# A change to a kernel

A Trainium2 kernel in raw Bass. Each change is traced through the code before it is run; then its result is given, and at the end why.

## The inputs

The reference program's inputs, by name, type and shape:

~~~text
x: float32 [4, 512, 512]
ctx_1024: float32 [4, 512, 256]
fside_BxSx2_0: float32 [4, 512, 2]
L0_attn_Wq: float32 [512, 512]
L0_attn_Wk: float32 [512, 512]
L0_attn_Wv: float32 [512, 512]
L0_attn_Wbeta: float32 [16, 512]
L0_attn_Wg1: float32 [32, 512]
L0_attn_Wg2: float32 [512, 32]
L0_attn_g_norm: float32 [512]
L0_attn_Wo: float32 [512, 512]
L0_xattn_in_proj_w: float32 [512, 256]
L0_xattn_conv_w: float32 [512, 1, 4]
L0_xattn_conv_b: float32 [512]
L0_xattn_x_proj_w: float32 [48, 512]
L0_xattn_dt_proj_w: float32 [512, 16]
L0_xattn_dt_proj_b: float32 [512]
L0_xattn_A_log: float32 [512, 16]
L0_xattn_D: float32 [512]
L0_ffn_up_weight: float32 [2048, 512]
L0_ffn_down_weight: float32 [512, 2048]
L0_ffn_up_scale: float32 [2048]
L0_ffn_down_scale: float32 [512]
L0_ffn_output_scale: float32 [1]
L1_attn_w_qkv: float32 [512, 1536]
L1_attn_b_qkv: float32 [1536]
L1_attn_pool_q: float32 [4, 512]
L1_attn_w_lm_qkv: float32 [512, 1536]
L1_attn_b_lm_qkv: float32 [1536]
L1_attn_w_lm_out: float32 [512, 512]
L1_attn_b_lm_out: float32 [512]
L1_attn_w_l2t_q: float32 [512, 512]
L1_attn_b_l2t_q: float32 [512]
L1_attn_w_l2t_out: float32 [512, 512]
L1_attn_b_l2t_out: float32 [512]
L1_attn_w_lm_kv: float32 [512, 1024]
L1_attn_b_lm_kv: float32 [1024]
L1_attn_w_out: float32 [512, 512]
L1_attn_b_out: float32 [512]
L1_attn_w_gate: float32 [512, 32]
L1_attn_b_gate: float32 [32]
L1_xattn_Wq: float32 [512, 512]
L1_xattn_Wkv: float32 [256, 1024]
L1_xattn_Wout: float32 [512, 512]
L1_xattn_bout: float32 [512]
L1_ffn_w1: float32 [1408, 512]
L1_ffn_w2: float32 [1408, 512]
L1_ffn_w3: float32 [512, 1408]
~~~

## The kernel

This version passes the check below. Parts that the changes do not touch are left out, as marked.

~~~python
from contextlib import ExitStack
import numpy as np
import concourse.bass as bass
from concourse import mybir
F32 = mybir.dt.float32
BF16 = mybir.dt.bfloat16
ALU = mybir.AluOpType
ACT = mybir.ActivationFunctionType
AX = mybir.AxisListType
P = 128
B, L, D = 4, 512, 512
T = L // P
C = D // P
# ... lines 14 to 16 left out
class Signals:
    def __init__(self, nc, ctx, stages, per, unrolled):
        self.nc, self.ctx, self.stages, self.per, self.unrolled = nc, ctx, stages, per, unrolled
        self.sems, self.risen, self.slots, self.bases, self.by_pool_dma = {}, {}, {}, {}, set()
        self.total = {}
        begun = {}
        for stage in stages:
            names = [name for name in per if name.startswith(stage + "_") and ":" not in name]
            for name in names:
                self.bases[name] = begun.get(per[name + ":slot"], 0)
            for name in names:
                begun[per[name + ":slot"]] = self.bases[name] + per[name + ":total"]
    def slot(self, name):
        if name not in self.slots:
            stage = name.split("_")[0]
            self.slots[name] = self.per.get(name + ":slot", sum(n.startswith(stage + "_") for n in self.slots))
        return self.slots[name]
    def __getitem__(self, name):
        slot = self.slot(name)
        if slot not in self.sems:
            self.sems[slot] = self.ctx.enter_context(self.nc.semaphore(f"signal{slot}"))
        self.risen.setdefault(name, 0)
        return self.sems[slot]
    def base(self, name):
        return self.bases.get(name, 0)
class Engine:
    def __init__(self, e, name, signals):
        self.e, self.name, self.s, self.b = e, name, signals, 0
    def at(self, name, k=None):
        per = self.s.per.get(name, 1)
        k = per if k is None else k
        return self.s[name], self.b * per + (self.s.base(name) + k)
    def on(self, name, turn, k=None):
        per = self.s.per.get(name, 1)
        return self.s[name], self.s.base(name) + turn * per + (per if k is None else k)
    def at_all(self, name):
        return self.s[name], self.s.base(name) + self.s.per.get(name, 1)
    def at_last_turn(self, name):
        return self.at(name, 0)
    def up(self, name, by=1):
        sem = self.s[name]
        self.s.risen[name] += by
        self.s.total[name] = self.s.total.get(name, 0) + by * (1 if isinstance(self.b, int) else B)
        if self.name == "pool" and by == 16:
            self.s.by_pool_dma.add(name)
        return sem, by
    def up_step(self, stage):
        return self.up(f"{stage}_{self.name}_step")
    def at_step(self, stage):
        name = f"{stage}_{self.name}_step"
        if stage in self.s.unrolled:
            return self.s[name], self.s.base(name) + self.s.risen[name]
        return self.at(name, self.s.risen[name])
class Ring:
    def __init__(self, stage, ps, first, count, plan, width=1):
        self.stage, self.ps, self.first, self.count, self.width = stage, ps, first, count, width
        self.index, self.by, per = {}, [], {}
        for i, (name, eng) in enumerate(plan):
            per[eng] = per.get(eng, 0) + 1
            self.index[name] = i
            self.by.append((eng, per[eng]))
        self.per = per
    def bank(self, name):
        at = self.first + self.index[name] % self.count * self.width
        return self.ps[:, at, :] if self.width == 1 else self.ps[:, at:at + self.width, :]
    def at_free(self, pe, name):
        i = self.index[name]
        if i >= self.count:
            eng, k = self.by[i - self.count]
        else:
            last = max(j for j in range(len(self.by)) if j % self.count == i)
            eng, k = self.by[last][0], 0
        return pe.at(f"{self.stage}_emptied_by_{eng}", k)
    def at_filled(self, eng, name):
        return eng.at(f"{self.stage}_filled", self.index[name] + 1)
    def at_emptied(self, eng, name):
        by, k = self.by[self.index[name]]
        return eng.at(f"{self.stage}_emptied_by_{by}", k)
    def at_all_emptied(self, pe):
        return [pe.at(f"{self.stage}_emptied_by_{eng}", k) for eng, k in self.per.items()]
    def fill(self, pe, name):
        rise = pe.up(f"{self.stage}_filled")
        assert pe.s.risen[f"{self.stage}_filled"] == self.index[name] + 1, name
        return rise
    def empty(self, eng, name):
        rise = eng.up(f"{self.stage}_emptied_by_{eng.name}")
        assert (eng.name, eng.s.risen[f"{self.stage}_emptied_by_{eng.name}"]) == self.by[self.index[name]], name
        return rise
class Arena:
    def __init__(self, tensor, start=0):
        self.t, self.at = tensor, start
    def __call__(self, *shape, dt=F32):
        n = int(np.prod(shape))
        words = n if dt == F32 else (n + 1) // 2
        v = self.t[:, self.at:self.at + words]
        self.at += words
        assert self.at <= self.t.shape[1], self.at
        if dt != F32:
            v = v.bitcast(dt)
        if len(shape) > 1:
            names = "abcdef"[:len(shape)]
# ... lines 118 to 123 stand in the diff
    shape[axis] = n
    return a.broadcast_to(shape)
def load_weight(eng, name, dst, src):
    eng.e.dma_start(dst, src.rearrange("(c p) n -> p c n", p=P)).then_inc(*eng.up(name, 16))
# ... lines 128 to 141 left out
def pe_project(pe, ring, name, lhsT, rhs, chunks, n=BANK, first=None):
# ... lines 143 to 150 left out
def pe_narrow(pe, ring, name, xT, w, n):
    pe.e.wait_ge(*ring.at_free(pe, name))
    ps = ring.bank(name)
    for k in range(C):
        for t in range(T):
            ins = pe.e.matmul(ps[32 * t:32 * t + n, :P], w[:, k, :], xT[:, k, t * P:(t + 1) * P],
# ... lines 157 to 164 stand in the diff
        self.rstd = carve(T)
    def dve_tile(self, dve, r, t):
        dve.e.bn_stats(self.stats[:, t, :], r[:, t, :]).then_inc(*dve.up(f"{self.stage}_stats"))
    def dve_finish(self, dve, r, out):
        self.dve_moments(dve)
        self.dve_scale(dve, r, out)
    def dve_moments(self, dve):
        s = self.stage
        dve.e.wait_ge(*dve.at(f"{s}_stats"))
        dve.e.tensor_copy(self.rstd, self.stats[:, :, 0])
        for t in range(T):
            ins = dve.e.bn_aggr(self.mv[:, t, :], self.stats[:, t, :])
            if t < T - 1:
                ins.then_inc(*dve.up(f"{s}_aggregated"))
        ins.then_inc(*dve.up_step(s))
        dve.e.wait_ge(*dve.at_step(s))
        dve.e.wait_ge(*dve.at(f"{s}_aggregated"))
        dve.e.tensor_scalar(self.std, self.mv[:, :, 1], LN_EPS, None, ALU.add).then_inc(*dve.up(f"{s}_var"))
    def dve_scale(self, dve, r, out):
        s = self.stage
        dve.e.wait_ge(*dve.at(f"{s}_std"))
        dve.e.reciprocal(self.rstd, self.std).then_inc(*dve.up_step(s))
        dve.e.wait_ge(*dve.at_step(s))
        for t in range(T):
            dve.e.tensor_scalar(out[:, t, :], r[:, t, :], self.mv[:, t, 0:1],
                                         self.rstd[:, t:t + 1], ALU.subtract, ALU.mult).then_inc(*dve.up(f"{s}_normed"))
    def act_sqrt(self, act):
        act.e.wait_ge(*act.at(f"{self.stage}_var"))
        act.e.activation(self.std, self.std, ACT.Sqrt).then_inc(*act.up(f"{self.stage}_std"))
def sp_load_x(sp, stage, x, src):
    sp.e.wait_ge(*sp.at_last_turn(f"{stage}_stored"))
# ... lines 196 to 200 left out
def sp_load_residual(sp, stage, xr, src):
    sp.e.wait_ge(*sp.at_last_turn(f"{stage}_stored"))
    sp.e.wait_ge(*sp.at_all(f"{stage}_weights"))
    sp.e.dma_start(xr, src[sp.b].rearrange("(t p) d -> p t d", p=P)).then_inc(*sp.up(f"{stage}_residual", 16))
def sp_store_x(sp, stage, dst, out):
# ... lines 206 to 215 stand in the diff
        assert dead[0] <= self.next.early_from and self.next.early_end <= dead[1], (dead, self.next.early_from, self.next.early_end)
        for at in reads:
            sp.e.wait_ge(*at)
        sp.e.wait_ge(*sp.on(f"{self.name}_stored", b))
# ... lines 220 to 230 left out
class Delta(Stage):
# ... lines 232 to 236 left out
    H, HD = 16, 32
# ... lines 238 to 241 left out
    STEPS = T * NQ
    def __init__(self, io, carve, ps, x_in, x_out):
        s = self
        s.io, s.x_in, s.x_out, s.ps = io, x_in, x_out, ps
        W = s.E * P
# ... lines 247 to 258 stand in the diff
        s.K = carve(2, T, W)
        s.ss, s.oss = carve(T, 8), carve(T, 8)
        s.KT, s.KZ = carve(s.E, L), carve(s.E, s.G, L)
        s.QT = carve(2, s.E, L)
        s.mb, s.A = carve(s.N, s.Q), carve(s.N, s.Q)
# ... lines 264 to 267 left out
        s.bk, s.bv, s.xv = carve(T, W), carve(T, W), carve(T, W)
# ... lines 269 to 273 left out
        s.norm = Norm("delta", carve)
        s.ring = Ring("delta", ps, 0, 6, list(s.plan()))
# ... lines 276 to 611 left out
        for at in range(8):
# ... lines 613 to 651 left out
    def act_tokens(self, act, b):
# ... lines 653 to 662 left out
        e.activation(s.beta.rearrange("p t h -> p (t h)"), R.bank(("beta", b))[:, :T * s.H], ACT.Sigmoid).then_inc(*R.empty(act, ("beta", b)))
# ... lines 664 to 821 left out
        at = lambda v, c: v.rearrange("p (t h) j -> p t h j", t=T)[:, :, c * s.G:(c + 1) * s.G, :]
# ... lines 823 to 833 left out
    def dve_beta_v(self, dve, n, h):
# ... lines 835 to 840 left out
        dve.e.tensor_tensor(w(s.bv[:, 2 * h:2 * h + 2]), w(ps), spread(s.beta[:, 2 * h:2 * h + 2, s.heads(n)], 3, s.HD), ALU.mult).then_inc(*R.empty(dve, ("V", n, h)))
# ... lines 842 to 897 left out
    def dve_residual(self, dve, b):
        s, R = self, self.ring
        x = s.x[:, b % 2]
        for t in range(T):
# ... lines 902 to 904 left out
            s.norm.dve_tile(dve, x, t)
        dve.b = b
        s.norm.dve_moments(dve)
        dve.b = 0
class Scan(Stage):
    name, pool_works, unrolled = "scan", True, True
# ... lines 911 to 916 left out
    SLOTS, HS = 9, 6
# ... lines 918 to 926 left out
    def __init__(self, io, carve, ps, x_in, x_out):
        s = self
        s.io, s.x_in, s.x_out, s.ps = io, x_in, x_out, ps
        s.pad, s.early_from = s.K - 1, carve.at
        s.wi, s.ctx, s.wk = carve(s.CC, D), carve(s.CC, s.pad + L), carve(s.K, s.CC, len(s.PE_CONV) * P)
        s.up = carve(len(s.POOL_CONV), s.pad + L)
        s.taps = carve(s.K, L)
        s.dead = (s.early_from, carve.at)
# ... lines 935 to 949 stand in the diff
                yield c, g, c * self.G + g, (b * C + c) * self.G + g
    def soft(self, what, b, k):
        s = self
        own = (s.FIRST_SOFT[what].get(k, []) if b == 0 else []) + s.OWN_SOFT[what].get(k, [])
        return [(b, c) for c in own] + ([(b + 1, c) for c in s.NEXT_SOFT[what].get(k, [])] if b + 1 < B else [])
# ... lines 955 to 966 left out
    def sp_before(self, sp):
        s = self
        sp.e.wait_ge(*sp.at_all("scan_wdt_zero"))
        sp.e.dma_start(s.wdt[:s.R, :], s.io["B_dtT"]).then_inc(*sp.up("scan_late", 16))
    def pool_before(self, pool):
        s = self
        pool.e.memset(s.wdt, 0.0).then_inc(*pool.up("scan_wdt_zero"))
# ... lines 974 to 976 left out
        for c in range(C):
            pool.e.tensor_tensor(s.diag[:, c, :], s.ident, s.Dp[:, c:c + 1].to_broadcast([P, P]), ALU.mult).then_inc(*pool.up("scan_diag"))
# ... lines 979 to 992 left out
        sp.b = b
# ... lines 994 to 996 left out
    def pe_in(self, pe, b, c, half=None):
# ... lines 998 to 1009 left out
        else:
            at = P * s.PE_CONV.index(c)
# ... lines 1012 to 1030 left out
    def pool_tap(self, pool, b, c, k):
        s, e = self, pool.e
        pool.b = b
        if k == 0:
# ... lines 1035 to 1037 left out
            pool.e.wait_ge(*pool.at("scan_pool_conv", s.POOL_CONV.index(c)))
        e.tensor_tensor(s.taps[:, k], s.up[:, c, k:k + L], s.cw[:, c, k:k + 1].to_broadcast([P, L]), ALU.mult).then_inc(*pool.up_step("scan"))
    def pool_add_tap(self, pool, b, c, k):
        s, e = self, pool.e
        pool.b = b
        pool.e.wait_ge(*pool.at_step("scan"))
# ... lines 1044 to 1047 left out
        else:
            ins.then_inc(*pool.up_step("scan"))
    def act_u(self, act, b):
# ... lines 1051 to 1056 left out
        for c in range(C):
            if c in s.POOL_CONV:
                act.e.wait_ge(*act.at("scan_pool_conv", s.POOL_CONV.index(c) + 1))
# ... lines 1060 to 1081 left out
        sp.b = b
        sp.e.wait_ge(*sp.at("scan_xd"))
        sp.e.dma_start(s.io["d_bc"][b].rearrange("a n l -> (a n) l"), s.xd[s.R:s.R + 2 * s.N, :]).then_inc(*sp.up("scan_bc_kept", 16))
    def sp_rows(self, sp, b, g):
        s = self
        sp.b = b
# ... lines 1088 to 1096 left out
        sp.e.dma_start(s.bc[:, turn % s.SLOTS], src).then_inc(*sp.up(f"scan_rows{g}", 16))
    def pe_dt(self, pe, b, c):
# ... lines 1099 to 1106 left out
        pe.e.matmul(s.soft_bank(b, c), s.wdt[:32, c * P:(c + 1) * P], s.xd[:32, :], start=True, stop=True).then_inc(*pe.up("scan_raw"))
# ... lines 1108 to 1131 left out
    def act_ln(self, act, b, c):
# ... lines 1133 to 1136 left out
        act.e.activation(s.lw[:, c % 2], s.w[:, c % 2], ACT.Ln).then_inc(*act.up("scan_ln"))
    def dve_log(self, dve, b, c):
# ... lines 1139 to 1141 left out
        e.scalar_tensor_tensor(s.lw[:, c % 2], s.w[:, c % 2], 1.0, s.lw[:, c % 2], ALU.is_gt, ALU.mult).then_inc(*dve.up("scan_log"))
    def pool_dt(self, pool, b, c):
# ... lines 1144 to 1147 left out
        pool.e.tensor_tensor(s.dt[:, b % 2, c], s.v[:, c % 2], s.lw[:, c % 2], ALU.add).then_inc(*pool.up("scan_dt"))
# ... lines 1149 to 1154 left out
    def dve_drive(self, dve, b, c, g):
# ... lines 1156 to 1165 left out
        dve.e.tensor_tensor(s.h[:, i % s.HS].rearrange("p (w l) -> p w l", w=s.W), spread(s.ps[:, s.DTU, :], 1, s.W), s.bc[:, turn % s.SLOTS, 0], ALU.mult).then_inc(*dve.up("scan_driven"))
# ... lines 1167 to 1188 left out
    def pool_weigh(self, pool, b, c, g):
# ... lines 1190 to 1194 left out
        pool.e.tensor_tensor(h, h, s.bc[:, turn % s.SLOTS, 1], ALU.mult).then_inc(*pool.up("scan_hC"))
# ... lines 1196 to 1213 left out
        sp.b = b
# ... lines 1215 to 1220 left out
    def act_gate(self, act, b):
# ... lines 1222 to 1225 left out
        act.e.activation(s.sz, s.x[:, b % 2], ACT.Silu).then_inc(*act.up("scan_gate"))
    def dve_gated(self, dve, b, c):
# ... lines 1228 to 1231 left out
        dve.e.tensor_tensor(s.u[:, b % 2, c, :], s.ps[:, s.Y, :], s.sz[:, c, :], ALU.mult).then_inc(*dve.up("scan_yz"))
    def pe_turned(self, pe, b, t):
# ... lines 1234 to 1236 left out
        pe.e.wait_ge(*pe.at("scan_r", t) if b < B - 1 else pe.at("scan_scanned"))
# ... lines 1238 to 1244 left out
    def dve_residual(self, dve, b, t):
# ... lines 1246 to 1249 left out
        dve.e.tensor_tensor(x, x, s.ps[:, s.TAIL if b < B - 1 else t, :], ALU.add).then_inc(*dve.up("scan_r"))
        dve.e.wait_ge(*dve.at("scan_r", t + 1))
# ... lines 1252 to 1262 left out
    def dve_shift(self, dve, b):
        s, norm = self, self.norm
        dve.b = b
        dve.e.wait_ge(*dve.at("scan_std"))
        dve.e.reciprocal(norm.rstd, norm.std).then_inc(*dve.up_step("scan"))
        dve.e.wait_ge(*dve.at_step("scan"))
        dve.e.scalar_tensor_tensor(s.shift, norm.mv[:, :, 0], -1.0, norm.rstd, ALU.mult, ALU.mult).then_inc(*dve.up("scan_shift"))
    def act_normed(self, act, b, t):
# ... lines 1271 to 1274 left out
        act.e.activation(x, x, ACT.Identity, bias=s.shift[:, t:t + 1], scale=s.norm.rstd[:, t:t + 1]).then_inc(*act.up("scan_normed"))
    def sp_store(self, sp, b):
        s = self
        sp.b = b
# ... lines 1279 to 1424 left out
class SignFFN(Stage):
# ... lines 1426 to 1433 left out
    def __init__(self, io, carve, ps, x_in, x_out):
        s = self
        s.io, s.x_in, s.x_out = io, x_in, x_out
        s.early_from = carve.at
        s.up = carve(C, s.F, dt=BF16)
# ... lines 1439 to 1445 stand in the diff
        s.xp = [carve(C, L, dt=BF16) for _ in range(3)]
        s.rest = carve(2, L)
        s.h, s.hr, s.ys = carve(2, L), carve(2, L), carve(2, L)
        s.hp = [carve(s.FC, L, dt=BF16) for _ in range(3)]
        s.wq = carve(s.WF, dt=BF16)
        s.wsum, s.wmean, s.winv, s.wdeq = carve(4), carve(4), carve(4), carve(4)
        s.norm = Norm("sign", carve)
        s.ring = Ring("sign", ps, 0, 8, list(s.plan()))
# ... lines 1454 to 1564 left out
    def act_all(self, act):
        s, e, R = self, act.e, self.ring
        for b in range(B):
            for m in range(s.FC):
                if m == 0 and b:
                    act.b = b - 1
                    s.norm.act_sqrt(act)
# ... lines 1572 to 1579 left out
        s.norm.act_sqrt(act)
# ... lines 1581 to 1611 left out
    def dve_y(self, dve, b, t):
# ... lines 1613 to 1625 left out
        s.norm.dve_tile(dve, s.x[:, b % 2], t)
# ... lines 1627 to 1641 left out
    def dve_all(self, dve):
# ... lines 1643 to 1645 left out
        for b in range(B):
            for m in range(s.FC):
                if m == 0 and b:
                    dve.b = b - 1
                    s.norm.dve_scale(dve, s.x[:, dve.b % 2], s.x[:, dve.b % 2])
# ... lines 1651 to 1669 left out
            s.norm.dve_moments(dve)
            dve.b = 0
        dve.b = B - 1
        s.norm.dve_scale(dve, s.x[:, dve.b % 2], s.x[:, dve.b % 2])
        dve.b = 0
class Landmark(Stage):
    name, pool_works, unrolled = "landmark", True, True
    H, DH, M, S = 32, 16, 4, 64
    NB = L // S
    NL = NB * M
    HC = P // DH
    EPS = 1e-9
    N, NG = C * T, 2 * T
    SLOTS = 3
# ... lines 1684 to 1698 left out
            "landmark_dve_step", "landmark_pool_step")
    BY_ITEM = ("landmark_kz", "landmark_p", "landmark_factor", "landmark_scaled")
    BY_GLOBAL = ("landmark_g_exp", "landmark_g_factor", "landmark_g_scaled")
    BY_TURNED = ("landmark_swapped0", "landmark_swapped1", "landmark_cos", "landmark_sin", "landmark_rot")
# ... lines 1703 to 1710 stand in the diff
        s.wk, s.wq, s.cos, s.sin = carve(C, D), carve(C, D), carve(L), carve(L)
# ... lines 1712 to 1724 stand in the diff
        s.lp, s.l2z = carve(2, D), carve(C, s.NB, s.HC, s.M)
        s.cs, s.cT, s.cmx, s.rows, s.rowsg = carve(2, D), carve(4, P), carve(s.H), carve(2, P), carve(P)
        s.sc, s.p, s.pT = carve(2, D), carve(3, D), carve(2, 4, P)
        s.masks = s.sc[:, 1, :T * s.NL].rearrange("p (t n) -> p t n", t=T)
        s.gate, s.rgate, s.rungated = carve(T, s.H), carve(2, T, s.H), carve(2, T, s.H)
        s.ls, s.gs = carve(3, s.HC), carve(3, 16)
        s.mx = carve(2, 16)
        s.lmT, s.sm = carve(C, s.NL), carve(C, s.NL)
        s.PQ = carve(C, s.HC, s.M)
        s.norm = Norm("landmark", carve)
        s.steps = list(s.schedule())
        s.ring = Ring("landmark", ps, 0, 7, [e for step in s.steps for e in s.entries(*step)])
# ... lines 1737 to 1744 left out
    def schedule(self):
        s = self
        fronts = lambda table, k, b: [(what, b, i) for what, i in table.get(k, [])] if b < B else []
# ... lines 1748 to 1779 left out
        elif chain in ("pool_v", "read_v", "ls"):
# ... lines 1781 to 1795 left out
    def matrix(self, pe, name, b):
        s = self
        i = s.use[name, b]
        pe.e.wait_ge(*pe.on(f"landmark_w{i % s.SLOTS}", 0, 16 * (i // s.SLOTS + 1)))
        return s.w[:, i % s.SLOTS]
# ... lines 1801 to 1817 left out
    def sp_late(self, sp):
        s, io = self, self.io
        for dst, src in ((s.bg, io["D_bg"]), (s.bv, io["D_bqkv"][2 * D:])):
            sp.e.dma_start(dst, src.partition_broadcast(P)).then_inc(*sp.up("landmark_late", 16))
        for dst, src in ((s.blk, "D_blk"), (s.blo, "D_blo"), (s.bl2o, "D_bl2o"), (s.bgk, "D_bgk"), (s.gm32, "c_group32"),
                         (s.sc[:, 0, :s.S], "c_local"), (s.masks, "c_global"), (s.valid, "c_valid0"), (s.pair, "c_pair")):
            sp.e.dma_start(dst, io[src]).then_inc(*sp.up("landmark_late", 16))
        sp.e.dma_start(s.m_lm[:s.NL], io["c_landmark"]).then_inc(*sp.up("landmark_late", 16))
        for dst, src in ((s.blv, io["D_blm"][2 * D:]), (s.bgv, io["D_bkv"][D:]), (s.bo, io["D_bo"])):
# ... lines 1827 to 1834 left out
    def sp_matrix(self, sp):
        s, i = self, self.loaded
        if i >= s.SLOTS:
            sp.e.wait_ge(*s.ring.at_filled(sp, s.last_read(*s.uses[i - s.SLOTS][:2])))
        source, part = s.MATRICES[s.uses[i][0]]
        load_weight(sp, f"landmark_w{i % s.SLOTS}", s.w[:, i % s.SLOTS], s.io[source][:, part * D:(part + 1) * D])
        s.loaded = i + 1
    def sp_vv(self, sp, b):
# ... lines 1843 to 1846 left out
        for half in range(2):
            for b2 in range(2):
                sp.e.dma_start(s.VV[64 * half:64 * half + 64].rearrange("p (t b) d -> p t b d", b=2)[:, :, b2, :],
# ... lines 1850 to 1901 left out
    def pool_g_scale(self, pool, b, i):
# ... lines 1903 to 1905 left out
        pool.e.tensor_tensor(p, p, spread(s.gs[:, i % 3], 2, s.NL), ALU.mult).then_inc(*pool.up("landmark_g_scaled"))
# ... lines 1907 to 1922 left out
    def pool_pairs(self, pool, b, i):
# ... lines 1924 to 1929 left out
        pool.e.tensor_tensor(v, v, spread(s.pair, 1, 16), ALU.mult).then_inc(*pool.up("landmark_vv"))
    def pool_all(self, pool):
        s = self
        turned = []
        for phase, b, k, chain, front in s.steps:
# ... lines 1935 to 1948 left out
            if phase == "local" and k == 13:
                pool.e.wait_ge(*pool.on("landmark_residual", b))
                for t in range(T):
                    pool.e.tensor_tensor(s.x[:, t], s.x[:, t], s.bo, ALU.add).then_inc(*pool.up("landmark_biased"))
# ... lines 1953 to 2001 left out
    def pe_small_turned(self, pe, name, b):
# ... lines 2003 to 2005 left out
        e.transpose(R.bank((name, b))[:, :P], s.rows[:, s.SMALL.index(name) % 2, :], s.ident).then_inc(*R.fill(pe, (name, b)))
# ... lines 2007 to 2035 left out
        elif step in ("pool_T", "read_T"):
# ... lines 2037 to 2041 left out
        elif step in ("pool_v", "read_v"):
            s.pe_pool_values(pe, step, b)
            return
        elif step in s.SMALL:
# ... lines 2046 to 2056 left out
        elif step in ("lv", "gv"):
# ... lines 2058 to 2197 left out
    def act_front(self, act, what, b, i):
# ... lines 2199 to 2208 left out
        elif what == "r":
# ... lines 2210 to 2215 left out
            e.activation(s.raw[:, j % 2], R.bank(name), ACT.Identity, bias=(s.bq, s.bk)[w][:, c:c + 1], scale=(s.DH ** -0.5, 1.0)[w]).then_inc(*R.empty(act, name))
    def act_landmarks(self, act, step, b):
# ... lines 2218 to 2222 left out
        elif step in ("pool_T", "read_T"):
            act.e.wait_ge(*R.at_filled(act, name))
            e.activation(s.cT.rearrange("p a n -> p (a n)"), R.bank(name), ACT.Copy).then_inc(*R.empty(act, name))
        elif step == "ls":
            act.e.wait_ge(*act.on("landmark_ls_shifted", b))
            e.activation(s.lp[:s.NL], s.lp[:s.NL], ACT.Exp).then_inc(*act.up("landmark_lp_exp"))
        elif step == "lpT":
            act.e.wait_ge(*R.at_filled(act, name))
            e.activation(s.cT.rearrange("p a n -> p (a n)")[:, :8 * s.NL], R.bank(name)[:, :8 * s.NL], ACT.Copy).then_inc(*R.empty(act, name))
        elif step == "loT":
            act.e.wait_ge(*R.at_filled(act, name))
            e.activation(s.sm, R.bank(name)[:, :C * s.NL].rearrange("p (c n) -> p c n", c=C), ACT.Copy).then_inc(*R.empty(act, name))
# ... lines 2235 to 2261 left out
    def act_out(self, act, b, c):
# ... lines 2263 to 2267 left out
        act.e.activation(s.lT[:, c], s.ro.bank(name), ACT.Copy).then_inc(*s.ro.empty(act, name))
# ... lines 2269 to 2322 left out
    def dve_front(self, dve, what, b, i):
# ... lines 2324 to 2328 left out
        elif what == "gate":
            dve.e.wait_ge(*R.at_filled(dve, name))
            e.tensor_tensor(s.gate, R.bank(name)[:, :T * s.H].rearrange("p (t h) -> p t h", t=T), spread(s.bg, 1, T), ALU.add).then_inc(*R.empty(dve, name))
        elif what == "v":
# ... lines 2333 to 2336 left out
            e.tensor_tensor(s.v[:, b % 2, i, :], R.bank(name), s.bv, ALU.add).then_inc(*R.empty(dve, name))
# ... lines 2338 to 2353 left out
    def dve_pool(self, dve, step, b):
        s, e, R, st, w = self, dve.e, self.ring, "landmark", step[:4]
        dve.e.wait_ge(*R.at_filled(dve, (step, b)))
        s.dve_shift(dve, s.cs[:, 0, :], R.bank((step, b)), None, s.cmx[:, :s.NB], s.NB, s.S).then_inc(*R.empty(dve, (step, b)))
    def dve_pool_weights(self, dve, step, b):
# ... lines 2359 to 2361 left out
        e.tensor_reduce(s.cmx[:, :s.NB], blocks(s.cs[:, 0, :]), AX.X, ALU.add).then_inc(*dve.up_step(st))
        dve.e.wait_ge(*dve.at_step(st))
        e.reciprocal(s.cmx[:, :s.NB], s.cmx[:, :s.NB]).then_inc(*dve.up_step(st))
        dve.e.wait_ge(*dve.at_step(st))
        e.tensor_tensor(blocks(s.cs[:, 0, :]), blocks(s.cs[:, 0, :]), spread(s.cmx[:, :s.NB], 2, s.S), ALU.mult).then_inc(*dve.up(f"landmark_{w}_weights"))
# ... lines 2367 to 2381 left out
    def dve_rows(self, dve, name, b):
# ... lines 2383 to 2385 left out
        dve.e.tensor_copy(s.rows[:, s.SMALL.index(name) % 2, :], R.bank(rows)[:, :P]).then_inc(*R.empty(dve, rows))
    def dve_landmark_k(self, dve, name, ps, bias):
        s, e, R, st = self, dve.e, self.ring, "landmark"
        kT = s.cs[:, 0, :C * s.NL].rearrange("p (c n) -> p c n", c=C)
        e.tensor_tensor(kT, ps, spread(bias, 2, s.NL), ALU.add).then_inc(*R.empty(dve, name))
        dve.e.wait_ge(*R.at_emptied(dve, name))
        for c in range(C):
            e.tensor_tensor(s.kz[:, c], spread(kT[:, c, :], 1, s.HC), spread(s.bm16, 2, s.NL), ALU.mult).then_inc(*dve.up_step(st) if c < C - 1 else dve.up("landmark_kz2"))
    def dve_small(self, dve, step, b):
# ... lines 2395 to 2400 left out
        elif step in ("lq", "l2q"):
            e.scalar_tensor_tensor(s.sm, ps, s.DH ** -0.5, spread(s.blq if step == "lq" else s.bl2q, 2, s.NL), ALU.mult, ALU.add).then_inc(*R.empty(dve, name))
            if step == "l2q":
                dve.e.wait_ge(*R.at_emptied(dve, name))
                for c in range(C):
                    e.tensor_tensor(s.l2z[:, c], spread(s.sm[:, c, :].rearrange("p (n m) -> p n m", m=s.M), 2, s.HC),
                                    spread(spread(s.bm16, 1, s.NB), 3, s.M), ALU.mult).then_inc(*dve.up("landmark_l2z"))
        else:
            e.tensor_tensor(s.lmT, s.lmT, ps, ALU.add).then_inc(*R.empty(dve, name))
            dve.e.wait_ge(*R.at_emptied(dve, name))
            e.tensor_tensor(s.lmT, s.lmT, spread(s.blo if step == "lout" else s.bl2o, 2, s.NL), ALU.add).then_inc(*dve.up("landmark_lm"))
# ... lines 2412 to 2417 left out
    def dve_landmarks(self, dve, step, b):
# ... lines 2419 to 2423 left out
        elif step in ("pool_T", "read_T"):
# ... lines 2425 to 2430 left out
        elif step in s.SMALL:
            s.dve_rows(dve, step, b)
        elif step in ("lv", "gv"):
            dve.e.wait_ge(*R.at_filled(dve, name))
            values = s.cs[:, 1, :]
            e.tensor_tensor(values, R.bank(name), s.blv if step == "lv" else s.bgv, ALU.add).then_inc(*R.empty(dve, name))
            dve.e.wait_ge(*R.at_emptied(dve, name))
            if step == "lv":
                e.tensor_tensor(s.vz, values.rearrange("p (g h d) -> p g h d", g=8, h=4), spread(spread(s.gm32, 1, 8), 3, s.DH), ALU.mult).then_inc(*dve.up("landmark_vz"))
            else:
                if b == 0:
                    dve.e.wait_ge(*dve.at_all("landmark_vzp_zero"))
                for h in range(2):
                    e.tensor_tensor(s.vzp.rearrange("p (c a) g j d -> p c a g j d", a=2)[:, :, h, h],
                                    values.rearrange("p (c a j d) -> p c a j d", c=C, a=2, j=4)[:, :, h],
                                    spread(spread(s.gm32, 1, C), 3, s.DH), ALU.mult).then_inc(*dve.up("landmark_vz"))
        elif step == "ls":
            for i in range(2):
                dve.e.wait_ge(*R.at_filled(dve, ("ls", b, i)))
                e.tensor_tensor(s.lp[:s.NL, i, :].rearrange("p (h n) -> p h n", n=s.NL), R.bank(("ls", b, i))[:s.NL].rearrange("p (h n) -> p h n", n=s.NL),
                                spread(s.m_lm[:s.NL], 1, 16), ALU.add).then_inc(*R.empty(dve, ("ls", b, i)))
            dve.e.wait_ge(*R.at_emptied(dve, ("ls", b, 1)))
            s.dve_shift(dve, lp, lp, None, cmx, s.H, s.NL).then_inc(*dve.up("landmark_ls_shifted"))
        elif step == "lpT":
            dve.e.wait_ge(*dve.on("landmark_lp_exp", b))
            e.tensor_reduce(cmx, lp.rearrange("p (h n) -> p h n", h=s.H), AX.X, ALU.add).then_inc(*dve.up_step(st))
# ... lines 2457 to 2461 left out
        elif step == "lo":
            dve.e.wait_ge(*R.at_filled(dve, name))
            e.tensor_tensor(s.cs[:s.NL, 0, :].rearrange("p (h d) -> p h d", h=s.H), R.bank(name)[:s.NL].rearrange("p (h d) -> p h d", h=s.H),
                            spread(cmx, 2, s.DH), ALU.mult).then_inc(*R.empty(dve, name))
# ... lines 2466 to 2492 left out
    def dve_global(self, dve, b, k):
        s, e, R, st = self, dve.e, self.ring, "landmark"
        hv = lambda v: v.rearrange("p (h n) -> p h n", n=s.NL)
        i = s.item(k + 1, s.NG)
        if i is not None:
# ... lines 2498 to 2503 left out
            if t == 0:
                e.tensor_tensor(p, p, spread(s.valid, 1, 16), ALU.mult).then_inc(*dve.up_step(st))
# ... lines 2506 to 2512 left out
        if i is not None:
# ... lines 2514 to 2518 left out
            s.dve_shift(dve, sc, R.bank(name), None, s.mx[:, i % 2], 16, s.NL).then_inc(*R.empty(dve, name))
        if k - 1 in (T, 2 * T):
            for c in range(k // T * 2 - 2, k // T * 2):
                dve.e.wait_ge(*R.at_filled(dve, ("go", b, c)))
                dve.e.wait_ge(*s.ro.at_emptied(dve, ("o", b, c)))
                e.tensor_tensor(s.lT[:, c], s.lT[:, c], R.bank(("go", b, c)), ALU.add).then_inc(*R.empty(dve, ("go", b, c)))
    def dve_y(self, dve, b, t):
# ... lines 2526 to 2530 left out
        s.norm.dve_tile(dve, s.x, t)
        if t == T - 1:
            dve.b = b
            s.norm.dve_moments(dve)
            dve.b = 0
    def dve_scale(self, dve, b):
        dve.b = b
        self.norm.dve_scale(dve, self.x, self.x)
        dve.b = 0
    def dve_all(self, dve):
# ... lines 2541 to 2543 left out
        dve.e.tensor_copy(s.m_gl, s.masks).then_inc(*dve.up("landmark_masks"))
# ... lines 2545 to 2565 left out
class Cross(Stage):
    name, pool_works, unrolled = "cross", True, True
    H, DH = 32, 16
# ... lines 2569 to 2574 left out
    KEYS = L // P
    STEPS = HU * T
    SLOTS, AHEAD = 4, 3
# ... lines 2578 to 2580 left out
    RING = ("cross_filled", "cross_emptied_by_act", "cross_emptied_by_dve", "cross_max_filled", "cross_max_emptied_by_dve",
            "cross_exp_filled", "cross_exp_emptied_by_act", "cross_av_filled", "cross_av_emptied_by_act", "cross_dve_step", "cross_pool_step")
    BY_BATCH = ("cross_x", "cross_pos", "cross_ctx", "cross_sines", "cross_residual", "cross_biased", "cross_stored", "cross_normed",
                "cross_var", "cross_std", "cross_stats", "cross_aggregated")
    def __init__(self, io, carve, ps, x_in, x_out):
# ... lines 2586 to 2591 stand in the diff
        s.x, s.ctx, s.pos = carve(T, D), carve(s.CC, L), carve(L)
        s.early_end = carve.at
        s.rows_from = carve.at
        s.Qs, s.Ks = carve(s.SLOTS, s.HU, L, dt=BF16), carve(s.SLOTS, s.HU, L, dt=BF16)
# ... lines 2596 to 2604 left out
        s.at, s.aT = carve(T, P), carve(C, L)
        s.norm = Norm("cross", carve)
        s.ring = Ring("cross", ps, 6, 2, [(name, s.EMPTIES[name[0]]) for i in s.iterations() for _, name in s.misc(i)])
# ... lines 2608 to 2654 left out
    def sp_before(self, sp):
        s, io = self, self.io
        load_weight(sp, "cross_late", s.wo, io["E_wo"])
        sp.e.dma_start(s.bo, io["E_bo"].partition_broadcast(P)).then_inc(*sp.up("cross_late", 16))
# ... lines 2659 to 2670 left out
    def sp_rows(self, sp, u, half):
        s = self
        sp.e.wait_ge(*s.ring.at_emptied(sp, ("mT", u, half)))
        for a in range(3):
            sp.e.dma_start(s.Qs[96 + a:97 + a, u % s.SLOTS, s.G * half:s.G * (half + 1)],
# ... lines 2676 to 2683 left out
    def sp_stack(self, sp, f, w):
# ... lines 2685 to 2690 left out
        if f >= s.SLOTS:
            sp.e.wait_ge(*s.rexp.at_filled(sp, (f - s.SLOTS, s.STEPS - 1)))
# ... lines 2693 to 2695 left out
        dst = (s.Qs, s.Ks)[w][:, f % s.SLOTS]
# ... lines 2697 to 2760 left out
    def pool_all(self, pool):
        s = self
        for i in s.iterations():
# ... lines 2764 to 2767 left out
            if i > 0 and i % C == 3:
# ... lines 2769 to 2772 left out
                for t in range(T):
                    pool.e.tensor_tensor(s.xr[:, t], s.xr[:, t], s.bo, ALU.add).then_inc(*pool.up("cross_biased"))
# ... lines 2775 to 2791 left out
        elif what in ("Rq", "Rk"):
# ... lines 2793 to 2834 left out
    def pe_max(self, pe, u, m):
        s, slot, h, t = self, u % self.SLOTS, m // T, m % T
# ... lines 2837 to 2844 left out
    def pe_exp(self, pe, u, i):
        s, slot = self, u % self.SLOTS
# ... lines 2847 to 2868 left out
    def pe_all(self, pe):
        s = self
        for i in s.iterations():
            misc = dict(s.misc(i))
            for m in range(s.STEPS):
# ... lines 2874 to 2877 left out
                if m % s.G == 1:
                    g, k, _ = s.head((m - 5) % s.STEPS)
# ... lines 2880 to 2888 left out
    def act_misc(self, act, name):
# ... lines 2890 to 2905 left out
        elif what in ("Rq", "Rk"):
# ... lines 2907 to 2911 left out
        elif what == "V":
            if u >= s.SLOTS:
                act.e.wait_ge(*s.rav.at_filled(act, (u - s.SLOTS, 1)))
# ... lines 2915 to 2924 left out
    def act_exp(self, act, u, i):
        s = self
        g, k, j = s.head(i)
        if j == 0:
            before = (u * 2 + g) * s.KEYS + k - 2
            if before >= 0:
                bu, bg, bk = before // (2 * s.KEYS), before // s.KEYS % 2, before % s.KEYS
                if bk < s.KEYS - 1:
                    act.e.wait_ge(*act.on("cross_weighed", bu, bg * (s.KEYS - 1) + bk + 1))
                else:
                    act.e.wait_ge(*s.rav.at_filled(act, (bu, bg)))
# ... lines 2936 to 3034 left out
class Ternary(Stage):
# ... lines 3036 to 3040 left out
    START = 19728
# ... lines 3042 to 3048 left out
        s.early_from = carve.at
# ... lines 3050 to 3061 left out
        s.norm = Norm("ternary", carve)
        s.ring = Ring("ternary", ps, 0, 8, list(s.plan()))
# ... lines 3064 to 3136 left out
    def act_all(self, act):
        s, e, R = self, act.e, self.ring
        for i in s.steps():
# ... lines 3140 to 3146 left out
            if i > T and i % T == 2:
                act.b = i // T - 1
                s.norm.act_sqrt(act)
# ... lines 3150 to 3173 left out
        s.norm.act_sqrt(act)
# ... lines 3175 to 3216 left out
        for k, (at, n) in enumerate(s.PARTS):
# ... lines 3218 to 3232 left out
    def dve_y(self, dve, j):
# ... lines 3234 to 3240 left out
        s.norm.dve_tile(dve, x, t)
        if t == T - 1:
            dve.b = b
            s.norm.dve_moments(dve)
# ... lines 3245 to 3261 left out
    def dve_scale(self, dve, b):
        x = self.x[:, b % 3]
        dve.b = b
        self.norm.dve_scale(dve, x, x)
        dve.b = 0
STAGES = [Delta, Scan, SignFFN, Landmark, Cross, Ternary]
def build(nc, io, per):
    with ExitStack() as ctx:
        arena = ctx.enter_context(nc.sbuf_tensor("arena", [P, 53000], F32))
        ps = ctx.enter_context(nc.psum_tensor("ps", [P, 8, BANK], F32))
        signals = Signals(nc, ctx, [cls.name for cls in STAGES], per, [cls.name for cls in STAGES if cls.unrolled])
        xs = [io["x"]] + [io[f"d_x{i}"] for i in range(len(STAGES) - 1)] + [io["out"]]
        stages = [cls(io, Arena(arena, cls.START), ps, xs[i], xs[i + 1]) for i, cls in enumerate(STAGES)]
        for stage, following in zip(stages, stages[1:]):
# ... lines 3276 to 3285 stand in the diff
            for i, stage in enumerate(stages):
                memory_free(sp, i)
                stage.sp_before(sp)
                if stage.unrolled:
# ... lines 3290 to 3293 left out
            memory_free(sp, len(stages))
        @block.gpsimd
        def _(e):
            pool = Engine(e, "pool", signals)
            for i, stage in enumerate(stages):
# ... lines 3299 to 3306 left out
        def _(e):
            act = Engine(e, "act", signals)
            for i, stage in enumerate(stages):
# ... lines 3310 to 3317 left out
        def _(e):
            dve = Engine(e, "dve", signals)
            for i, stage in enumerate(stages):
# ... lines 3321 to 3328 left out
        def _(e):
            pe = Engine(e, "pe", signals)
            for i, stage in enumerate(stages):
# ... lines 3332 to 3337 left out
                        stage.pe_turn(pe)
        per_turn = dict(signals.risen)
        for name, risen in signals.risen.items():
            stage = next(stage for stage in stages if name.startswith(stage.name + "_"))
            if stage.unrolled:
                per_turn[name] = risen // stage.turns(name)
            per_turn[name + ":total"] = signals.total.get(name, 0)
            kind = [n for n in signals.slots if n.startswith(stage.name + "_") and (n in signals.by_pool_dma) == (name in signals.by_pool_dma)]
            per_turn[name + ":slot"] = kind.index(name) + (100 if name in signals.by_pool_dma else 0)
        for i, name in enumerate(name for stage in stages for name in stage.EARLY):
            per_turn[name + ":slot"] = 200 + i
        return per_turn
SCRATCH = {
    "d_parts": (2, 2, 8, 16, 3, L), "d_signs": (P, 32, 512), "d_w": (3, P, C * 1408), "d_deq": (P, 4), "d_bc": (B, 2, 16, L), "d_a": (4, 32, 32, 32), "d_t": (4, 32, 32, 32),
    **{f"d_x{i}": (B, L, D) for i in range(5)},
}
HALVES = ("d_parts", "d_signs", "d_w")
# ... lines 3355 to 3384 left out
def layouts(i):
# ... lines 3386 to 3401 left out
    for n, k in (("wqkv", "w_qkv"), ("bqkv", "b_qkv"), ("wlm", "w_lm_qkv"), ("blm", "b_lm_qkv"), ("wlo", "w_lm_out"),
                 ("wl2q", "w_l2t_q"), ("wl2o", "w_l2t_out"), ("wkv", "w_lm_kv"), ("bkv", "b_lm_kv"), ("wo", "w_out"),
                 ("bo", "b_out"), ("wg", "w_gate"), ("bg", "b_gate")):
# ... lines 3405 to 3414 left out
def program(nc, arrays, per):
    io = {n: nc.dram_tensor("in_" + n, a.shape, mybir.dt.from_np(a.dtype), kind="ExternalInput").ap()
          for n, a in arrays.items()}
    io |= {n: nc.dram_tensor(n, s, BF16 if n in HALVES else F32).ap() for n, s in SCRATCH.items()}
    io["out"] = nc.dram_tensor("out", (B, L, D), F32, kind="ExternalOutput").ap()
    return build(nc, io, per)
def kernel(**inputs):
# ... lines 3422 to 3426 left out
    per = program(new(), arrays, {})
    nc = new()
    program(nc, arrays, per)
    r = run_bass_kernel_spmd(nc, [{"in_" + n: a for n, a in arrays.items()}], core_ids=[0])
    return r.results[0]["out"]
~~~

## The check

Each version is built for the chip and then run in the instruction-level simulator with its race detector on. The run must end, and the outputs must be finite and agree with the reference within bounds. A version can fail by a data race, a semaphore race, a deadlock, NaN or inf, wrong values, a read of memory that it has not written, or a refusal by the build. The simulator fills memory that was never written with NaN and refuses most reads of bytes that still belong to an earlier tile. The race detector takes semaphore waits and drains, with what follows from them, as order. Queue order serves between TensorE's matmuls and transposes, except in the row-tile case below; on another engine it does not order a compute instruction's write after an earlier compute instruction's read, whatever the distance. It also counts as data races, when nothing orders them, two engines on one PSUM bank and 32-partition quadrant, reads included; two matmuls from different row tiles of one tiling mode into one bank and quadrant; and two Pool instructions in which different Q7 cores both read or both write the same 16 partitions, the cores being counted from each operand's start partition. A wait on an engine's compute instruction covers its earlier compute instructions. Most reads of SBUF or PSUM bytes last written under another tensor's name are refused, padding included.

## Change 1, to the kernel above

~~~diff
--- before.py
+++ after.py
@@ -118,6 +118,9 @@
             v = v.rearrange(f"p ({' '.join(names)}) -> p {' '.join(names)}",
                             **{n: s for n, s in zip(names[1:], shape[1:])})
         return v
+    def skip_to(self, at):
+        assert self.at <= at, (self.at, at)
+        self.at = at
 def spread(ap, axis, n):
     a = ap.unsqueeze(axis)
     shape = list(a.shape)
@@ -157,8 +160,11 @@
                               start=(k == 0), stop=(k == C - 1))
     ins.then_inc(*ring.fill(pe, name))
 class Norm:
+    AT = 52960
     def __init__(self, stage, carve):
         self.stage = stage
+        assert carve.at <= self.AT, carve.at
+        carve = Arena(carve.t, self.AT)
         self.stats = carve(T, 6)
         self.mv = carve(T, 2)
         self.std = carve(T)
@@ -206,10 +212,13 @@
     sp.e.wait_ge(*sp.at(f"{stage}_normed"))
     sp.e.wait_ge(*sp.at_all(f"{stage}_weights"))
     sp.e.dma_start(dst[sp.b].rearrange("(t p) d -> p t d", p=P), out).then_inc(*sp.up(f"{stage}_stored", 16))
+X_AT, Y_AT = 10240, 8352
 class Stage:
     pool_works, unrolled, ONCE, EARLY, START = False, False, (), (), 0
     def turns(self, name):
         return 1 if name in self.ONCE or name.endswith(("_weights", "_late")) else B
+    def quiet(self, eng):
+        return self.ring.at_emptied(eng, ("y", B - 1, T - 1))
     def sp_before(self, sp):
         pass
     def sp_next(self, sp, dead, reads, b=0):
@@ -247,12 +256,13 @@
         s.wq, s.wk, s.wv, s.xT = (carve(C, D) for _ in range(4))
         s.dead = (0, carve.at)
         s.wo = carve(C, D)
+        carve.skip_to(X_AT)
+        s.x = carve(2, T, D)
         s.wb, s.wg1, s.wg2 = carve(C, s.H), carve(C, s.HD), carve(D)
         s.gn = carve(C)
         s.ident, s.bm, s.gm = carve(P), carve(P), carve(s.G)
         s.m_strict, s.m_causal = carve(s.Q), carve(s.Q)
         s.id32 = carve(s.Q, s.Q)
-        s.x = carve(2, T, D)
         s.ogT = carve(C, L)
         s.g1 = carve(L)
         s.beta = carve(T, s.H)
@@ -935,15 +945,20 @@
         s.wx, s.cw, s.cb, s.dtb, s.A, s.Dp = carve(C, s.R + 2 * s.N), carve(C, s.K), carve(C), carve(C), carve(C, s.N), carve(C)
         s.ident = carve(P)
         s.early_end = carve.at
-        s.wdt, s.diag = carve(D), carve(C, P)
+        s.wdt, s.diag, s.lw = carve(D), carve(C, P), carve(2, L)
+        carve.skip_to(X_AT)
+        s.x = carve(2, T, D)
         s.u, s.dt = carve(2, C, L), carve(2, C, L)
         s.xd = carve(L)
-        s.v, s.e, s.w, s.lw = (carve(2, L) for _ in range(4))
+        s.v, s.e, s.w = (carve(2, L) for _ in range(3))
         s.bc = carve(s.SLOTS, 2, s.W, L)
         s.h = carve(s.HS, s.W * L)
-        s.x, s.sz = carve(2, T, D), carve(C, L)
-        s.norm, s.shift = Norm("scan", carve), carve(T)
+        s.sz = carve(C, L)
+        s.shift = carve(T)
+        s.norm = Norm("scan", carve)
         s.dA = ps[:, 0:4, :].rearrange("p (a w) l -> p a w l", w=s.W)
+    def quiet(self, eng):
+        return eng.on("scan_r", B - 1, T)
     def order(self, b):
         for c in range(C):
             for g in range(self.G):
@@ -1439,7 +1454,9 @@
         s.us, s.ident = carve(s.FC), carve(P)
         s.early_end = carve.at + T * D
         s.x = carve(2, T, D)
+        assert carve.at <= X_AT
         s.w = carve(3, s.WF)
+        assert X_AT + 2 * T * D <= carve.at
         s.dead = (carve.at - 3 * s.WF, carve.at - s.WF)
         s.down = carve(s.FC, D, dt=BF16)
         s.ds, s.os, s.ones = carve(D), carve(1), carve(P)
@@ -1703,8 +1720,11 @@
     def __init__(self, io, carve, ps, x_in, x_out):
         s = self
         s.io, s.x_in, s.x_out = io, x_in, x_out
-        s.w, s.lT = carve(s.SLOTS, C, D), carve(C, L)
-        s.bv, s.early_from = carve(D), carve.at
+        s.w = carve(s.SLOTS, C, D)
+        s.bv, s.blv, s.bgv, s.bo, s.bg = carve(D), carve(D), carve(D), carve(D), carve(s.H)
+        s.gm32, s.pair, s.valid = carve(4), carve(2 * s.DH), carve(s.NL)
+        carve.skip_to(Y_AT)
+        s.early_from = carve.at
         s.x, s.wg, s.ident = carve(T, D), carve(C, s.H), carve(P)
         s.bq, s.bk, s.blq, s.bl2q, s.pool, s.bm16 = carve(C), carve(C), carve(C), carve(C), carve(C, s.M), carve(s.HC)
         s.dead_from = carve.at
@@ -1712,13 +1732,12 @@
         s.early_end = carve.at
         s.xT, s.raw, s.sw, s.m1 = carve(C, L), carve(2, L), carve(2, L), carve(L)
         s.dead = (s.dead_from, carve.at)
-        s.blv, s.bgv, s.bo, s.bg = carve(D), carve(D), carve(D), carve(s.H)
         s.blk, s.blo, s.bl2o, s.bgk = (carve(C) for _ in range(4))
-        s.gm32 = carve(4)
+        s.lT = carve(C, L)
         s.identb, s.m_local, s.m_lm = carve(P, dt=BF16), carve(s.S, dt=BF16), carve(s.NL)
-        s.m_gl, s.valid = carve(T, s.NL, dt=BF16), carve(s.NL)
+        s.m_gl = carve(T, s.NL, dt=BF16)
         s.v, s.QT, s.KT = carve(2, T, D), carve(2, C, L), carve(2, C, L)
-        s.VV, s.pair = carve(s.NB, D), carve(2 * s.DH)
+        s.VV = carve(s.NB, D)
         s.Kz = carve(2, s.HC, P)
         s.gpT = s.Kz.rearrange("p i h n -> p (i h n)").rearrange("p (g l) -> p g l", g=4)
         s.kz, s.vz, s.vzp, s.lm4 = carve(C, s.HC, s.NL), carve(s.HC, 4, s.DH), carve(s.HC, 2, 4, s.DH), carve(C, 4, s.NL)
@@ -2586,6 +2605,7 @@
         s = self
         s.io, s.x_in, s.x_out, s.ps = io, x_in, x_out, ps
         s.V, s.E = carve(s.SLOTS, T, s.HU, s.VW), carve(2, s.G, L)
+        carve.skip_to(Y_AT)
         s.xr, s.bo, s.oS = carve(T, D), carve(D), carve(L)
         s.early_from = carve.at
         s.wq, s.wkv, s.ident, s.freq, s.sign = carve(C, D), carve(s.CC, 2 * D), carve(P), carve(P), carve(1)
@@ -3276,10 +3296,13 @@
             stage.next = following
         block = ctx.enter_context(nc.Block())
         def memory_free(eng, i):
-            if i:
-                name = f"{stages[i - 1].name}_stored"
-                eng.e.wait_ge(signals[name], signals.base(name) + B * per.get(name, 1))
             eng.b = 0
+            if i and eng.name == "sp":
+                eng.e.wait_ge(*eng.on(f"{stages[i - 1].name}_stored", B - 1))
+            elif i and eng.name == "dve":
+                eng.e.wait_ge(*eng.on(f"{stages[i - 1].name}_normed", B - 1))
+            elif i:
+                eng.e.wait_ge(*stages[i - 1].quiet(eng))
         @block.sync
         def _(e):
             sp = Engine(e, "sp", signals)
~~~

### Trace

1. The hunks in order.
 - `Arena.skip_to`: moves the carve cursor up, with an assert.
 - `Norm`: stats, mv, std, rstd go to the fixed words 52960 on, in every stage.
 - `X_AT, Y_AT` and `Stage.quiet`: a wait on the emptying of `("y", B - 1, T - 1)`.
 - Delta: `x` moves to 10240.
 - Scan: `lw` moves below 10240, `x` to 10240, `shift` before the norm; it gets its own `quiet` on `scan_r`.
 - SignFFN: two asserts that `x` lies below 10240 and `w` covers 10240 to 14336.
 - Landmark: small DMA-loaded operands move below 8352, `x` to 8352, `lT` higher.
 - Cross: `xr` moves to 8352.
 - `memory_free`: SP waits for the last store as before, DVE for the last `normed`, and Pool, ACT and PE only for `quiet`.

2. Norm size. 24 + 8 + 4 + 4 = 40 words, 52960 + 40 = 53000, the arena's exact length. The inner `Arena` does not advance the outer cursor, so anything carved after it could overlap. In the printed constructors only `Ring`s, steps or views follow, and Scan's `shift` was moved ahead of it. This closes.

3. Delta and Scan space. Delta's four matrices take 8192 words and `wo` 2048, giving 10240, so `skip_to(X_AT)` holds with equality. Scan's `early_end` must lie within Delta's dead range, at most 8192; `wdt`, `diag`, `lw` add 512 + 512 + 1024 = 2048, at most 10240. After `x`, 14336: `u`, `dt` reach 22528, `xd` 23040, `v`, `e`, `w` 26112. If W is 2, which the four-bank `dA` view suggests, `bc` gives 44544, `h` 50688, `sz` 52736, `shift` 52740. That is below 52960.

4. Landmark space in words. 6144 + 4·512 + 32 + 4 + 32 + 32 = 8292, at most 8352. From 8352: `x` 10400, `wg` and `ident` 10656, small ones 10696, `wk` to `sin` 15816, `xT` to `m1` 20424, the biases 20440, `lT` 22488, masks 22680, `v`, `QT`, `KT` 34968, `VV` 39064, `Kz` 41112, `kz` to `lm4` 44184, `lp`, `l2z` 46232, `cs` to `rowsg` 48184, `sc`, `p`, `pT` 51768, gates 52408, `ls`, `gs`, `mx` 52512, `lmT`, `sm`, `PQ` 52896. The bound is 52960, so it fits with 64 words (256 bytes per partition) left. Cross's HU, VW, CC and later carves are left out, so its total cannot be formed.

5. Does a next-stage engine overwrite the previous output before its store?
 - Delta to Scan: both hold `x` at 10240 to 14336, and the residual comes by DMA from SP, which waits for `stored`.
 - Scan to SignFFN: `w` covers those words; its loading lines are left out, though the name and asserts suggest DMA.
 - SignFFN to Landmark: Landmark's early range starts at 8352 and must lie inside SignFFN's dead range, which starts at `w`. So SignFFN's `x` ends by 8352. Landmark's operands below that, as far as printed, are filled by `sp_late` and `sp_matrix` from SP. `lT`, which ACT writes, was moved away.
 - Landmark to Cross: `x` and `xr` share 8352 to 10400 exactly; V and E must lie below by the assert.
 - Cross to Ternary: Ternary starts at 19728, above `xr`.
 This placement closes the store hazard on the printed lines.

6. Norm words between stages. DVE writes the next stage's `stats` only after `on(f"{...}_normed", B - 1)`. That value is base + (B − 1)·per + per, all rises of `normed`. For Scan, ACT raises part of `normed`'s count, so ACT's reads of `rstd` are covered too. This closes.

7. `quiet` values. `eng.b = 0` now stands before the waits, so `at` gives base + k, the ring's running count. `on("scan_r", B - 1, T)` gives base + 3·4 + 4 = base + 16 with per = 4. `plan()` and `EMPTIES` are left out, so whether `("y", 3, 3)` is a key of each ring is not visible.

8. Are the semaphores themselves still separate between stages? `Signals.slot` takes `per[name + ":slot"]`, and that is `kind.index(name)`, an index counted within one stage. So signal 7 of Delta and signal 7 of Scan are one hardware semaphore, unless the name is in `EARLY` (200 and up) or raised by a Pool DMA (100 and up). The values are kept apart only by `self.bases[name] = begun.get(...)`, the total of earlier stages on that slot. That arithmetic needs every rise of the earlier stage to have landed before the next stage raises the slot. The old line `B * per.get(name, 1)` on `stored` held all five engines until the tail of the previous stage was over.

9. What still rises after `quiet`. In `dve_residual` and `dve_y` the last tile's `dve_tile` follows the y addition, then `dve_moments`. So `stats`, `aggregated`, the DVE step, `var`, `std`, `normed` and `stored` all rise, for the last batch, after the point where Pool and PE are released. ACT passes `act_sqrt` first, so for it the open ones are the later DVE step, `normed` and `stored`. None of these seven names was moved to its own slot by the diff.

10. Which next-stage rises can come first? `sp_next` waits only for `on(f"{self.name}_stored", b)` with b = 0, so the next stage's early weights and inputs can be resident before the last batch ends. Scan's `pool_before` then does `memset(s.wdt, 0.0)` with `up("scan_wdt_zero")` and four `scan_diag` rises; PE and ACT can raise their counts (filled and emptied ones in a stage with a ring) and Pool its steps. These rise in slots 0 to some tens, which the previous stage also used.

11. The consequence by value. Suppose a PE or Pool signal of Scan has the slot of `delta_normed`, total 16, base 0. DVE has raised 12 for three batches; SP's wait for the last store needs 16. Four early rises from the next stage bring the count to 16 with no tile of batch 3 normalised. The wait is met by different increments. The same holds for `std`, `var` and `stats` waits. The Trainium skill (architecture page) says engines run in parallel and synchronise only through semaphores, so nothing else holds the early rise back.

12. Could the slots miss each other everywhere? The order of `signals.slots` follows first use, SP first, then Pool, ACT, DVE, PE; most lines that fix it are left out, so no exact collision can be numbered. Missing requires that, at all five boundaries, no tail slot still open for an engine coincides with a slot that this engine raises before `stored`. Nothing printed arranges this.

13. Ranking. The buffers look carefully placed; the riskiest, Landmark's low words, closes through SP's wait on `stored`. The semaphore slots were not adapted to the weaker barrier. The forecast is a semaphore race, with a data race only as its follower. A pass would need the hidden slot order to avoid every collision.

Verdict before the run: it fails with a semaphore race (chance of passing: 27 in 100).

### Result

The version failed with a semaphore race.

~~~text
SemaphoreRace: SP (I-518) waits for semaphore $121 signal19 >= 264, which can be met by SP (I-502) (incremented it to 152), SP (I-504) (incremented it to 168), SP (I-506) (incremented it to 184), SP (I-508) (incremented it to 200), SP (I-510) (incremented it to 216), SP (I-512) (incremented it to 232), SP (I-514) (incremented it to 248), SP (I-516) (incremented it to 264) and also by SP (I-502) (incremented it to 152), SP (I-504) (incremented it to 168), SP (I-506) (incremented it to 184), SP (I-508) (incremented it to 200), SP (I-510) (incremented it to 216), SP (I-512) (incremented it to 232), SP (I-514) (incremented it to 248), SP (I-516) (incremented it to 264), PE (I-21716) (incremented it to 265), PE (I-21721) (incremented it to 266), PE (I-21726) (incremented it to 267), PE (I-21731) (incremented it to 268): on hardware the wait may pass after either.
~~~

## Trying a fix

Steps 8 to 11 found this fault: SP's wait for signal19 >= 264, likely the last `scan_stored` (base 8 plus 256), counts eight DMA rises from 152 to 264, while four PE rises to 268, likely of the next stage, share that semaphore unordered.

~~~diff
--- before.py
+++ after.py
@@ -16,4 +16,7 @@
 ROUND = 1.5 * 2 ** 23
 class Signals:
+    TAIL = ("stats", "aggregated", "dve_step", "var", "std", "shift", "normed", "stored")
+    def in_tail(self, name):
+        return name.split("_", 1)[1] in self.TAIL and name not in self.by_pool_dma
     def __init__(self, nc, ctx, stages, per, unrolled):
         self.nc, self.ctx, self.stages, self.per, self.unrolled = nc, ctx, stages, per, unrolled
@@ -3366,5 +3369,8 @@
                 per_turn[name] = risen // stage.turns(name)
             per_turn[name + ":total"] = signals.total.get(name, 0)
-            kind = [n for n in signals.slots if n.startswith(stage.name + "_") and (n in signals.by_pool_dma) == (name in signals.by_pool_dma)]
+            if signals.in_tail(name):
+                per_turn[name + ":slot"] = 300 + signals.TAIL.index(name.split("_", 1)[1])
+                continue
+            kind = [n for n in signals.slots if n.startswith(stage.name + "_") and not signals.in_tail(n) and (n in signals.by_pool_dma) == (name in signals.by_pool_dma)]
             per_turn[name + ":slot"] = kind.index(name) + (100 if name in signals.by_pool_dma else 0)
         for i, name in enumerate(name for stage in stages for name in stage.EARLY):
~~~

Each tail kind gets one semaphore that all stages share. The next stage raises it only behind DVE's wait on `normed`, behind its own `var`, or behind SP's wait on `stored`, so no early PE, Pool or ACT rise can meet a tail wait. At most eight semaphores are added, and the ordinary slots shrink. The risks are another late name in left-out lines, and a data race that the first message hid. A pass is somewhat more likely than not. Chance of passing: 62 in 100.

The patched version passed the check.

The run confirms that moving the eight tail kinds off the per-stage slots is enough for the check; the patched version was not run on a chip. The patch cures the fault and adds no wait, so the early release through `quiet` stays whole. That the waiting name is `scan_stored` with base 8 guesses at left-out lines. No run tested one kind alone, `shift` included. Names outside both `TAIL` and `EARLY`, and any raised by a Pool DMA, keep slots that the stages share and rely on `TAIL` being complete.

## Why change 1 failed

A wait for the whole of the increments that it counts is safe if each increment that it does not count is ordered after the wait or after the increments that it counts. Slots taken from `kind.index(name)`, parted only by `Signals.bases`, need that order between stages. The old `memory_free` gave it by holding every engine for the last store. DMA rises still pending are the sharpest case: by the Trainium skill's page on DMA, only the full increment means that all data has landed, so on a chip the wait could pass too early as well.

The trace in hindsight. Steps 8 to 11 decided it. Step 11's `delta_normed` example was hypothetical; the reported wait is SP's on a signal raised by DMAs. Step 12 left the slot order open, and the result settles that a collision exists. Step 10 is too strong where it says that `sp_next` "waits only for" `stored` with b = 0: the printed lines first wait for every entry of `reads`, and 0 is only the default of `b`. Step 8 is stricter than the rule where it needs every rise of the earlier stage to have landed: a next-stage rise ordered after the waits on the slot is safe too. None of these slips changes the forecast. The doubt of step 7 about `("y", 3, 3)` did not come true: a missing key would have stopped the build, and the run got past it. The pass of the patched version, which leaves the placement of the buffers alone, agrees with steps 5 and 6.

To carry over. When a barrier between two phases is weakened for some engines, check every semaphore that both phases share: a base offset separates their values only if the later phase's rises are ordered after the earlier phase's rises, or after the waits on them.
